# A change to a kernel

A Trainium2 kernel in raw Bass. Each change is traced through the code before it is run; then its result is given, and at the end why.

## The inputs

From the reference program:

~~~python
kernel_name = 'mk_rec_standalone_d1_rec_r8_f2e3e9'
_drawn_inputs = setup_inputs
def setup_inputs(seed: int=0):
    np.random.seed(seed)
    _w = jnp.asarray
    def _rec_inputs():
        import jax
        import jax.numpy as jnp
        _rk = jax.random.key(seed)
        r_sequence_ids = jax.random.randint(jax.random.fold_in(_rk, 1), (512, 200), 35, 109962, jnp.int32)
        return r_sequence_ids
    r_sequence_ids = _rec_inputs()
    def _L0_rec_setup():
        import jax, jax.numpy as jnp
        import numpy as np
        N_ITEMS = 12500
        HIDDEN = 512
        BATCH = 64
        SEQ = 200
        key = jax.random.key(seed)
        k1, k2, k3 = jax.random.split(key, 3)
        sequence_ids = jax.random.randint(k1, (BATCH, SEQ), 0, 13750, dtype=jnp.int64 if jax.config.jax_enable_x64 else jnp.int32)
        emb_table = jax.random.normal(k2, (N_ITEMS, HIDDEN), dtype=jnp.float32) * 0.02
        proj_w = jax.random.normal(k3, (HIDDEN, N_ITEMS), dtype=jnp.float32) * 0.02
        proj_b = jnp.zeros((N_ITEMS,), dtype=jnp.float32)
        return {'sequence_ids': sequence_ids, 'emb_table': emb_table, 'proj_w': proj_w, 'proj_b': proj_b}
    _L0_rec_all = _L0_rec_setup()
    _L0_rec_in = {k: v for k, v in _L0_rec_all.items() if k in ('emb_table', 'proj_w', 'proj_b')}
    del _L0_rec_all
    return {'r_sequence_ids': r_sequence_ids, 'L0_rec_emb_table': _L0_rec_in['emb_table'], 'L0_rec_proj_w': _L0_rec_in['proj_w'], 'L0_rec_proj_b': _L0_rec_in['proj_b']}
def setup_inputs(seed=0):
    import zlib
    import numpy as np
    out = dict(_drawn_inputs(seed))
    spreads = {'L0_rec_proj_b': (0.0, 0.1)}
    factors = {'L0_rec_emb_table': 2.919, 'L0_rec_proj_w': 2.915}
    for name, (base, spread) in spreads.items():
        noise = np.random.default_rng([zlib.crc32(name.encode()), seed]).standard_normal(out[name].shape)
        drawn = base * np.exp(spread * noise) if base else spread * noise
        out[name] = jnp.asarray(drawn.astype(out[name].dtype))
    for name, factor in factors.items():
        out[name] = (out[name] * factor).astype(out[name].dtype)
    return out
~~~

## The kernel

This version passes the check below.

~~~python
from contextlib import ExitStack
import concourse.bass as bass
from concourse import mybir
ALU = mybir.AluOpType
ACT = mybir.ActivationFunctionType
AX = mybir.AxisListType
F32 = mybir.dt.float32
F32R = mybir.dt.float32r
I32 = mybir.dt.int32
U32 = mybir.dt.uint32
P = 128
PAIR = 2
SLOTS = 8
HALF = SLOTS // 2
LEFT, RIGHT, ALL = range(HALF), range(HALF, SLOTS), range(SLOTS)
RING = 5
LOW = 32
def build_program(nc, ids_dram, table_dram, weight_dram, bias_dram, out_dram):
    users, seq = ids_dram.shape
    items, hidden = table_dram.shape
    tiles = users // P
    depth = hidden // P
    chunk = items // (RING * RING)
    steps = items // (chunk * RING)
    late = 2
    middle = steps - 2 - late
    assert chunk * RING * steps == items and chunk <= 512 and chunk % 2 == 0 and tiles == 4 and middle == 1
    first_rounds = (3, 2)
    late_rounds = 5
    assert max(first_rounds[0] + 1, late_rounds) * SLOTS <= seq
    with ExitStack() as ctx:
        def sb(name, shape, dt):
            return ctx.enter_context(nc.sbuf_tensor(name, shape, dt))
        def ps(name, shape):
            return ctx.enter_context(nc.psum_tensor(name, shape, F32))
        def sem(name):
            return ctx.enter_context(nc.semaphore(name))
        ids = sb("ids", [P, tiles, seq], I32)
        keys = sb("keys", [P, tiles, seq], F32)
        top = sb("top", [P, tiles, SLOTS], F32)
        pick = sb("pick", [P, tiles, 2, SLOTS], I32)
        keep = sb("keep", [P, tiles, 2, SLOTS], F32)
        first = sb("first", [P, 2, SLOTS], F32)
        count = sb("count", [P, tiles], F32)
        denom = sb("denom", [P, tiles], F32)
        share = sb("share", [P, tiles], F32)
        most = sb("most", [1, tiles], F32)
        within = sb("within", [1, tiles], F32)
        most_up = sb("most_up", [1, tiles], I32)
        halves = sb("halves", [1, tiles], I32)
        loops_up = sb("loops_up", [1, tiles], I32)
        loops = sb("loops", [1, tiles], I32)
        valid = ids[:, :, :].bitcast(F32)
        rows = sb("rows", [P, 2, SLOTS, hidden], F32)
        acc = sb("acc", [P, PAIR, 2, hidden], F32)
        diagonals = acc[:, 1, :, :].rearrange("p a n -> p (a n)").rearrange("p (k m) -> p k m", m=P)
        user_hi = sb("user_hi", [P, tiles, depth, P], F32R)
        user_lo = sb("user_lo", [P, tiles, depth, P], F32R)
        w_raw = sb("w_raw", [P, RING, depth, chunk], F32)
        w_hi = sb("w_hi", [P, RING, depth, chunk], F32R)
        w_lo = sb("w_lo", [P, RING, depth, chunk], F32R)
        out_sb = sb("out_sb", [P, RING, chunk], F32)
        bias_parts = sb("bias_parts", [P, steps, chunk], F32R)
        bias_flat = bias_parts[:, :, :].rearrange("p i n -> p (i n)")
        bias_raw = out_sb[:, :, :]
        pick_row = sb("pick_row", [P, RING, P], F32R)
        ident = sb("ident", [P, P], F32)
        share_diagonal = sb("share_diagonal", [P, P], F32)
        room = w_raw[:, RING - 1, :, :].rearrange("p k n -> p (k n)")
        ramp = room[:, 0:RING * P].bitcast(I32)
        pick_low = room[:, RING * P:2 * RING * P]
        ramp_sq = room[:, 2 * RING * P:(2 * RING + 1) * P].bitcast(I32)
        bias_wide = rows[:, 0, :, :].rearrange("p k n -> p (k n)")[:, 0:RING * chunk].rearrange(
            "p (j n) -> p j n", n=chunk)
        bias_row = rows[0:1, 1, :, :].rearrange("p k n -> p (k n)")[:, 0:RING * chunk]
        out_ps = [ps(f"out_ps{b}", [P, chunk]) for b in range(RING)]
        user_ps = [ps(f"user_ps{t}", [P, depth, P]) for t in range(PAIR)]
        count_ps = ps("count_ps", [P, tiles * P])
        ids_landed = sem("ids_landed")
        bias_landed = sem("bias_landed")
        ramps_made = sem("ramps_made")
        keys_made = sem("keys_made")
        counted = sem("counted")
        count_steps = sem("count_steps")
        bias_cleared = sem("bias_cleared")
        pick_row_steps = sem("pick_row_steps")
        ident_made = sem("ident_made")
        bias_rounded = sem("bias_rounded")
        counts_turned = sem("counts_turned")
        rounds_ready = sem("rounds_ready")
        sorted_steps = [sem(f"sorted_steps{q}") for q in range(tiles)]
        picks_ready = [[sem(f"picks_ready{q}_{h}") for h in range(2)] for q in range(tiles)]
        row_landed = [[[sem(f"row_landed{q}_{h}_{k}") for k in range(SLOTS)] for h in range(2)]
                      for q in range(tiles)]
        acc_cleared = sem("acc_cleared")
        diagonals_ready = sem("diagonals_ready")
        share_diagonal_ready = sem("share_diagonal_ready")
        rows_summed = sem("rows_summed")
        gathers_started = sem("gathers_started")
        rows_added = [sem(f"rows_added{q}") for q in range(tiles)]
        mean_steps = [sem(f"mean_steps{q}") for q in range(tiles)]
        mean_turned = [sem(f"mean_turned{q}") for q in range(tiles)]
        user_hi_ready = [sem(f"user_hi_ready{q}") for q in range(tiles)]
        user_lo_ready = [sem(f"user_lo_ready{q}") for q in range(tiles)]
        w_landed = [sem(f"w_landed{j}") for j in range(RING)]
        w_hi_ready = [sem(f"w_hi_ready{j}") for j in range(RING)]
        w_lo_ready = [sem(f"w_lo_ready{j}") for j in range(RING)]
        out_summed = [sem(f"out_summed{b}") for b in range(RING)]
        out_copied = [sem(f"out_copied{b}") for b in range(RING)]
        out_stored = [sem(f"out_stored{b}") for b in range(RING)]
        bias_row_landed = sem("bias_row_landed")
        spreads_started = sem("spreads_started")
        bias_wide_ready = [sem(f"bias_wide_ready{j}") for j in range(RING)]
        w_view = weight_dram.rearrange("(k p) n -> p k n", p=P)
        bias_view = bias_dram.rearrange("(i j n) -> j i n", j=RING, n=chunk)
        bias_line = bias_dram.rearrange("(o n) -> o n", o=1)
        block = ctx.enter_context(nc.Block())
        FIRST = ((0,), 0, 0, 0, 1)
        SECOND = ((0, 1), 1, 1, 1, 1)
        MIDDLE = ((0, 1), 3, 2, 2, 1)
        LATE = ((0, 1, 2), 3 + 2 * middle, 2 + middle, 2 + middle, 1)
        BACK_LATE = ((3,), 3 + 2 * middle + 3 * late, steps - 1, steps - 1, -1)
        BACK_MIDDLE = ((2, 3), 3 + 2 * middle + 4 * late, steps - 1 + late, steps - 1 - late, -1)
        BACK_FIRST = ((1, 2, 3), 5 + 4 * middle + 4 * late, 2 * steps - 2, 0, -1)
        all_uses = 4 * steps
        loads = steps - 1 + steps
        def place(leg, j, t):
            n = len(leg[0]) * j + t
            return n % RING, n // RING
        def place_first(leg, j, t):
            return j, t
        def uses(leg, i, before):
            return i * len(leg[0]) + (leg[1] + before)
        def columns(leg, i, j):
            return bass.ds(i * (leg[4] * RING * chunk) + (leg[3] * RING + j) * chunk, chunk)
        def half(q, r):
            return (r + (q == 3)) % 2
        least_halves = tuple(2 * n + 1 for n in first_rounds) + (2 * late_rounds - 1,) * (tiles - PAIR)
        def load_counts(engine):
            n_halves = [engine.value_load(halves[0:1, q:q + 1], min_val=least_halves[q],
                                          max_val=seq // HALF if q < PAIR else 2 * late_rounds)
                        for q in range(tiles)]
            n_doubles = [engine.value_load(loops[0:1, q:q + 1], min_val=(1, 2, 0, 0)[q],
                                           max_val=(seq // SLOTS + 1) // 2) for q in range(tiles)]
            return n_halves, n_doubles
        @block.sync
        def _(sp):
            sp.dma_start(ids[:, :, :], ids_dram.rearrange("(t p) s -> p t s", p=P)).then_inc(ids_landed, 16)
            sp.dma_start(bias_raw[0:RING], bias_view).then_inc(bias_landed, 16)
            sp.dma_start(bias_raw[LOW:LOW + RING], bias_view).then_inc(bias_landed, 16)
            after = ((0, 0, 0, 1), (0, 1, 0, 1), (0, 0, 0, 2), (0, 0, 6, 2), (1, 0, 0, 1))
            for j in range(RING):
                q, h, k, used = after[j]
                sp.wait_ge(row_landed[q][h][k], 16 * used)
                if j == RING - 1:
                    sp.wait_ge(ident_made, 1)
                    sp.wait_ge(pick_row_steps, 2)
                sp.dma_start(w_raw[:, j], w_view[:, :, columns(FIRST, 0, j)]).then_inc(w_landed[j], 16)
            def load(leg, i, j):
                n = i + leg[2]
                sp.wait_ge(w_hi_ready[j], n)
                sp.wait_ge(w_lo_ready[j], n)
                sp.dma_start(w_raw[:, j], w_view[:, :, columns(leg, i, j)]).then_inc(w_landed[j], 16)
            def load_bias(leg, i, m):
                if not (isinstance(m, int) and m == 0):
                    sp.wait_ge(bias_wide_ready[RING - 1], m)
                at = columns(leg, i, 0)
                sp.dma_start(bias_row, bias_line[:, bass.ds(at.start, RING * chunk)]).then_inc(bias_row_landed, 16)
            for leg, first_step, end in ((SECOND, 0, 1 + middle), (LATE, 0, late), (BACK_LATE, 1, late)):
                with sp.Fori(first_step, end) as i:
                    for j in range(RING):
                        load(leg, i, j)
            sp.wait_ge(mean_steps[tiles - 1], 1)
            load_bias(BACK_LATE, 0, 0)
            with sp.Fori(1, late) as i:
                load_bias(BACK_LATE, i, i)
            with sp.Fori(0, 2 + middle) as i:
                load_bias(BACK_MIDDLE, i, i + late)
                for j in range(RING):
                    load(BACK_MIDDLE, i, j)
        @block.gpsimd
        def _(pool):
            pool.iota(ramp_sq, [[-1, P]], base=0, channel_multiplier=1).then_inc(ramps_made, 1)
            pool.iota(ramp.rearrange("p (j m) -> p j m", m=P), [[-1, RING], [0, P]], base=0,
                      channel_multiplier=1).then_inc(ramps_made, 1)
            pool.memset(bias_parts[:, :, :].bitcast(F32), 0.0).then_inc(bias_cleared, 1)
            def gather(q, h, slots):
                for k in slots:
                    pool.indirect_dma_start(
                        rows[:, h, k, :], None, table_dram,
                        bass.IndirectOffsetOnAxis(pick[:, q, h, k:k + 1].bitcast(U32), 0),
                        bounds_check=items - 1, oob_is_err=False).then_inc(row_landed[q][h][k], 16)
            def start_round(q, h, used):
                pool.wait_ge(picks_ready[q][h], used + 1)
                pool.sem_inc(gathers_started, 1)
            for r in range(first_rounds[0]):
                start_round(0, r % 2, r // 2)
                gather(0, r % 2, ALL)
            pool.wait_ge(rounds_ready, 2)
            n_halves, n_doubles = load_counts(pool)
            with pool.Fori(0, n_doubles[0]) as d:
                start_round(0, 1, d + 1)
                gather(0, 1, LEFT)
                with pool.If(n_halves[0] > d * 4 + 7):
                    gather(0, 1, RIGHT)
                    with pool.If(n_halves[0] > d * 4 + 8):
                        start_round(0, 0, d + 2)
                        gather(0, 0, LEFT)
                        with pool.If(n_halves[0] > d * 4 + 9):
                            gather(0, 0, RIGHT)
            pool.wait_ge(rows_summed, first_rounds[0] * SLOTS)
            with pool.If(n_halves[0] > 2 * (first_rounds[0] + 1)):
                pool.wait_ge(rows_added[0], n_halves[0] * HALF)
                pool.sem_inc(gathers_started, 1)
            start_round(1, 0, 0)
            gather(1, 0, ALL)
            pool.wait_ge(rows_added[0], n_halves[0] * HALF)
            pool.sem_inc(gathers_started, 1)
            start_round(1, 1, 0)
            gather(1, 1, ALL)
            with pool.Fori(1, n_doubles[1]) as d:
                start_round(1, 0, d)
                gather(1, 0, LEFT)
                with pool.If(n_halves[1] > d * 4 + 1):
                    gather(1, 0, RIGHT)
                    with pool.If(n_halves[1] > d * 4 + 2):
                        start_round(1, 1, d)
                        gather(1, 1, LEFT)
                        with pool.If(n_halves[1] > d * 4 + 3):
                            gather(1, 1, RIGHT)
            pool.wait_ge(rows_added[1], n_halves[1] * HALF)
            pool.sem_inc(gathers_started, 1)
            def spread_bias(leg, i, m, last_leg, last):
                pool.wait_ge(bias_row_landed, m * 16 + 16)
                for j in range(RING):
                    if last_leg is None:
                        pool.wait_ge(mean_steps[tiles - 1], 1)
                    else:
                        width = len(last_leg[0])
                        b, before = place(last_leg, j, width - 1)
                        pool.wait_ge(out_copied[b], uses(last_leg, last, before + 2 - width))
                    pool.sem_inc(spreads_started, 1)
                    pool.partition_broadcast(bias_wide[:, j, :], bias_row[:, j * chunk:(j + 1) * chunk]
                                             ).then_inc(bias_wide_ready[j], 1)
            def rest(q):
                last = late_rounds - 1
                start_round(q, half(q, last), last // 2)
                gather(q, half(q, last), LEFT)
                with pool.If(n_halves[q] > 2 * last + 1):
                    gather(q, half(q, last), RIGHT)
                with pool.If(n_doubles[q] > 0):
                    with pool.Fori(0, n_doubles[q]) as d:
                        for r in (late_rounds, late_rounds + 1):
                            start_round(q, half(q, r), d + r // 2)
                            gather(q, half(q, r), ALL)
                    pool.wait_ge(rows_added[q], n_doubles[q] * (2 * SLOTS) + late_rounds * SLOTS)
                    pool.sem_inc(gathers_started, 1)
            with pool.Fori(0, (late_rounds - 1) // 2) as d:
                for r in range(2):
                    start_round(2, half(2, r), d)
                    gather(2, half(2, r), ALL)
            rest(2)
            pool.wait_ge(rows_added[2], (late_rounds - 1) * SLOTS)
            start_round(3, half(3, 0), 0)
            gather(3, half(3, 0), ALL)
            pool.wait_ge(rows_added[2], n_halves[2] * HALF)
            pool.sem_inc(gathers_started, 1)
            start_round(3, half(3, 1), 0)
            gather(3, half(3, 1), ALL)
            for r in range(2, late_rounds - 1):
                start_round(3, half(3, r), r // 2)
                gather(3, half(3, r), ALL)
            rest(3)
            spread_bias(BACK_LATE, 0, 0, None, None)
            with pool.Fori(1, late) as i:
                spread_bias(BACK_LATE, i, i, BACK_LATE, i)
            spread_bias(BACK_MIDDLE, 0, late, BACK_LATE, late)
            with pool.Fori(1, 2 + middle) as i:
                spread_bias(BACK_MIDDLE, i, i + late, BACK_MIDDLE, i)
        @block.tensor
        def _(pe):
            pe.wait_ge(counted, 2)
            pe.wait_ge(ident_made, 1)
            for q in range(tiles):
                mm = pe.matmul(count_ps[0:1, q * P:(q + 1) * P], count[:, q:q + 1], ident[:, :],
                               start=True, stop=True)
            mm.then_inc(counts_turned, 1)
            for r in range(first_rounds[0]):
                for n in ALL:
                    pe.wait_ge(row_landed[0][r % 2][n], 16 * (r // 2) + 16)
                    pe.wait_ge(diagonals_ready, r * SLOTS + n + 1)
                    for k in range(depth):
                        mm = pe.matmul(user_ps[0][:, k, :], rows[:, r % 2, n, k * P:(k + 1) * P], diagonals[:, n, :],
                                       start=(r == 0 and n == 0 and k == 0), stop=False)
                    mm.then_inc(rows_summed, 1)
            pe.wait_ge(share_diagonal_ready, 1)
            pe.wait_ge(mean_steps[0], 1)
            for k in range(depth):
                mm = pe.matmul(user_ps[0][:, k, :], acc[:, 0, 0, k * P:(k + 1) * P], share_diagonal[:, :],
                               start=False, stop=(k == depth - 1))
            mm.then_inc(mean_turned[0], 1)
            def turn_mean(q):
                pe.wait_ge(mean_steps[q], 2)
                for k in range(depth):
                    mm = pe.transpose(user_ps[q % PAIR][:, k, :], acc[:, q % PAIR, 0, k * P:(k + 1) * P], ident[:, :])
                mm.then_inc(mean_turned[q], 1)
            def user_parts_ready(q):
                pe.wait_ge(user_hi_ready[q], 1)
                pe.wait_ge(user_lo_ready[q], 1)
            def project(leg, i, j, t, b, before):
                forth, q = leg[4] > 0, leg[0][t]
                pe.wait_ge(w_hi_ready[j], i + (leg[2] + 1))
                pe.wait_ge(w_lo_ready[j], i + (leg[2] + 1))
                pe.wait_ge(out_copied[b], uses(leg, i, before) + 1)
                if forth:
                    at = bass.ds(i * chunk + leg[3] * chunk, chunk)
                    pe.matmul(out_ps[b][:, :], pick_row[:, j, :], bias_flat[:, at], start=True, stop=False)
                for k in range(depth):
                    hi, lo = user_hi[:, q, k, :], user_lo[:, q, k, :]
                    pe.matmul(out_ps[b][:, :], hi, w_hi[:, j, k, :], start=(not forth and k == 0), stop=False)
                    pe.matmul(out_ps[b][:, :], hi, w_lo[:, j, k, :], start=False, stop=False)
                    mm = pe.matmul(out_ps[b][:, :], lo, w_hi[:, j, k, :], start=False, stop=(k == depth - 1))
                mm.then_inc(out_summed[b], 1)
            def project_step(leg, i, turn=None):
                for j in range(RING):
                    if turn is not None and j == RING - 1:
                        turn_mean(turn)
                    for t in range(len(leg[0])):
                        project(leg, i, j, t, *place(leg, j, t))
            pe.wait_ge(bias_rounded, 3)
            pe.wait_ge(pick_row_steps, 2)
            user_parts_ready(0)
            for leg, t in ((FIRST, 0), (SECOND, 0), (SECOND, 1)):
                if t == 1:
                    turn_mean(1)
                    user_parts_ready(1)
                for j in range(RING):
                    project(leg, 0, j, t, *place_first(leg, j, t))
            project_step(MIDDLE, 0, turn=2)
            user_parts_ready(2)
            with pe.Fori(0, late - 1) as i:
                project_step(LATE, i)
            project_step(LATE, late - 1, turn=3)
            user_parts_ready(3)
            with pe.Fori(0, late) as i:
                project_step(BACK_LATE, i)
            with pe.Fori(0, 1 + middle) as i:
                project_step(BACK_MIDDLE, i)
            project_step(BACK_FIRST, 0)
        @block.scalar
        def _(act):
            for b in range(RING):
                act.sem_inc(out_copied[b], 1)
                act.sem_inc(out_stored[b], 16)
            def take_high(leg, i, j, where=place):
                if leg is None:
                    act.wait_ge(w_landed[j], 16)
                else:
                    act.wait_ge(w_landed[j], (i + (leg[2] + 1)) * 16 + 16)
                    b, before = where(leg, j, len(leg[0]) - 1)
                    act.wait_ge(out_summed[b], uses(leg, i, before) + 1)
                act.activation(w_hi[:, j], w_raw[:, j], ACT.Copy).then_inc(w_hi_ready[j], 1)
            def user_high(q):
                act.wait_ge(mean_turned[q], 1)
                act.activation(user_hi[:, q], user_ps[q % PAIR][:, :, :], ACT.Copy).then_inc(user_hi_ready[q], 1)
            def copy_out(leg, i, b, before):
                act.wait_ge(out_summed[b], uses(leg, i, before) + 1)
                act.wait_ge(out_stored[b], uses(leg, i, before) * 16 + 16)
                act.activation(out_sb[:, b, :], out_ps[b][:, :], ACT.Copy).then_inc(out_copied[b], 1)
            def store(leg, i, j, t, b, before):
                act.wait_ge(out_copied[b], uses(leg, i, before) + 2)
                q = leg[0][t]
                act.dma_start(out_dram[q * P:(q + 1) * P, columns(leg, i, j)], out_sb[:, b, :]
                              ).then_inc(out_stored[b], 16)
            def forth_step(leg, i, turned=None):
                width = len(leg[0])
                for j in range(RING):
                    if turned is not None and j == RING - 1:
                        user_high(turned)
                    for t in range(width):
                        if t == width - 1 and not (leg is LATE and turned is not None):
                            take_high(leg, i, j)
                        copy_out(leg, i, *place(leg, j, t))
                    for t in range(width):
                        store(leg, i, j, t, *place(leg, j, t))
            def back_step(leg, i, more=True):
                for j in range(RING):
                    if more:
                        take_high(leg, i, j)
                    for t in range(len(leg[0])):
                        store(leg, i, j, t, *place(leg, j, t))
            act.wait_ge(bias_cleared, 1)
            act.wait_ge(bias_landed, 32)
            for lo in (0, LOW):
                act.activation(bias_parts[lo:lo + RING], bias_raw[lo:lo + RING], ACT.Copy).then_inc(bias_rounded, 1)
            for j in range(RING):
                take_high(None, 0, j)
            act.wait_ge(bias_rounded, 3)
            user_high(0)
            for leg, t in ((FIRST, 0), (SECOND, 0), (SECOND, 1)):
                if t == 1:
                    user_high(1)
                for j in range(RING):
                    if t == len(leg[0]) - 1:
                        take_high(leg, 0, j, place_first)
                    copy_out(leg, 0, *place_first(leg, j, t))
                    if j > 0:
                        store(leg, 0, j - 1, t, *place_first(leg, j - 1, t))
                store(leg, 0, RING - 1, t, *place_first(leg, RING - 1, t))
            forth_step(MIDDLE, 0, turned=2)
            with act.Fori(0, late - 1) as i:
                forth_step(LATE, i)
            forth_step(LATE, late - 1, turned=3)
            with act.Fori(0, late) as i:
                back_step(BACK_LATE, i)
            with act.Fori(0, 1 + middle) as i:
                back_step(BACK_MIDDLE, i)
            back_step(BACK_FIRST, 0, more=False)
            for b in range(RING):
                act.wait_ge(out_stored[b], 16 * all_uses + 16)
        @block.vector
        def _(dve):
            taken = [[0] for _ in range(tiles)]
            ROUND_STEPS = 3
            def step(q, ins):
                taken[q][0] += 1
                ins.then_inc(sorted_steps[q], 1)
            def settled(q, base=0):
                dve.wait_ge(sorted_steps[q], base + taken[q][0])
            def refill(q, h, base=0):
                dve.tensor_scalar(pick[:, q, h, :], top[:, q, :], -1.0, float(items), ALU.mult, ALU.add
                                  ).then_inc(picks_ready[q][h], 1)
                step(q, dve.match_replace(keys[:, q, :], top[:, q, :], keys[:, q, :], 0.0))
                settled(q, base)
                step(q, dve.tensor_scalar(keep[:, q, h, :], pick[:, q, h, :], float(items), None, ALU.is_lt))
                step(q, dve.max(top[:, q, :], keys[:, q, :]))
            def first_refill(q, h):
                settled(q)
                step(q, dve.tensor_scalar(first[:, h, :], top[:, q, :], 1.0, None, ALU.max))
                settled(q)
                dve.tensor_scalar(pick[:, q, h, :], first[:, h, :], -1.0, float(items), ALU.mult, ALU.add
                                  ).then_inc(picks_ready[q][h], 1)
                step(q, dve.tensor_scalar(keep[:, q, h, :], top[:, q, :], 0.0, None, ALU.is_gt))
                step(q, dve.match_replace(keys[:, q, :], top[:, q, :], keys[:, q, :], 0.0))
                settled(q)
                step(q, dve.max(top[:, q, :], keys[:, q, :]))
            def add_rows(q, h, used, r, slots, between={}):
                for k in slots:
                    row, weight, total = rows[:, h, k, :], keep[:, q, h, k:k + 1], acc[:, q % PAIR, k % 2, :]
                    dve.wait_ge(row_landed[q][h][k], 16 * used + 16)
                    if isinstance(r, int) and r == 0 and k < 2:
                        dve.tensor_scalar(total, row, weight, None, ALU.mult).then_inc(rows_added[q], 1)
                    else:
                        dve.wait_ge(rows_added[q], SLOTS * r + k - 1)
                        dve.scalar_tensor_tensor(out=total, in0=row, scalar=weight, in1=total,
                                                 op0=ALU.mult, op1=ALU.add).then_inc(rows_added[q], 1)
                    for n, j in between.get(k, ()):
                        take_low(n, j)
            def end_round(q, h, r, used=None):
                dve.wait_ge(used or rows_added[q], SLOTS * r + SLOTS)
                settled(q, r * ROUND_STEPS)
                refill(q, h, r * ROUND_STEPS)
                taken[q][0] -= ROUND_STEPS
            def add_round(q, h, used, r, between={}):
                if isinstance(r, int) and r == 0:
                    settled(q)
                add_rows(q, h, used, r, ALL, between)
                end_round(q, h, r)
            def take_low(n, j):
                dve.wait_ge(w_hi_ready[j], n + 1)
                dve.tensor_tensor(w_lo[:, j], w_raw[:, j], w_hi[:, j].bitcast(F32), ALU.subtract
                                  ).then_inc(w_lo_ready[j], 1)
            def make_diagonals(r):
                settled(0, max(r - 1, 0) * ROUND_STEPS)
                for k in ALL:
                    if r > 0:
                        dve.wait_ge(rows_summed, SLOTS * (r - 1) + k + 1)
                    dve.tensor_scalar(diagonals[:, k, :], ident[:, :], keep[:, 0, r % 2, k:k + 1], share[:, 0:1],
                                      ALU.mult, ALU.mult).then_inc(diagonals_ready, 1)
            def mean(q):
                total = acc[:, q % PAIR, 0, :]
                dve.tensor_tensor(total, total, acc[:, q % PAIR, 1, :], ALU.add).then_inc(mean_steps[q], 1)
                dve.wait_ge(mean_steps[q], 1)
                dve.tensor_scalar(total, total, share[:, q:q + 1], None, ALU.mult).then_inc(mean_steps[q], 1)
            def user_low(q):
                dve.wait_ge(user_hi_ready[q], 1)
                dve.tensor_tensor(user_lo[:, q], user_ps[q % PAIR][:, :, :], user_hi[:, q].bitcast(F32), ALU.subtract
                                  ).then_inc(user_lo_ready[q], 1)
            dve.wait_ge(ids_landed, 16)
            for lot in (slice(0, 1), slice(1, tiles)):
                dve.tensor_scalar(keys[:, lot, :], ids[:, lot, :], -1.0, float(items), ALU.mult, ALU.add
                                  ).then_inc(keys_made, 1)
            dve.wait_ge(keys_made, 1)
            step(0, dve.max(top[:, 0, :], keys[:, 0, :]))
            dve.wait_ge(keys_made, 2)
            dve.tensor_scalar(valid, keys[:, :, :], 0.0, None, ALU.is_gt).then_inc(counted, 1)
            first_refill(0, 0)
            first_refill(0, 1)
            dve.tensor_reduce(count[:, :], valid, AX.X, ALU.add).then_inc(counted, 1)
            dve.wait_ge(ramps_made, 2)
            dve.tensor_scalar(ident[:, :], ramp_sq, 0.0, None, ALU.is_equal).then_inc(ident_made, 1)
            dve.wait_ge(counted, 2)
            dve.tensor_scalar(denom[:, :], count[:, :], 1.0, None, ALU.max).then_inc(count_steps, 1)
            dve.tensor_scalar(pick_low, ramp, float(LOW), None, ALU.is_equal).then_inc(pick_row_steps, 1)
            dve.wait_ge(count_steps, 1)
            dve.reciprocal(share[:, :], denom[:, :]).then_inc(count_steps, 1)
            dve.memset(acc[:, 0, :, :], 0.0).then_inc(acc_cleared, 1)
            dve.wait_ge(count_steps, 2)
            dve.wait_ge(ident_made, 1)
            make_diagonals(0)
            dve.wait_ge(pick_row_steps, 1)
            dve.scalar_tensor_tensor(out=pick_row[:, :, :].rearrange("p j m -> p (j m)"), in0=ramp, scalar=0.0,
                                     in1=pick_low, op0=ALU.is_equal, op1=ALU.add).then_inc(pick_row_steps, 1)
            dve.tensor_scalar(share_diagonal[:, :], ident[:, :], share[:, 0:1], None, ALU.mult
                              ).then_inc(share_diagonal_ready, 1)
            dve.wait_ge(counts_turned, 1)
            dve.tensor_reduce(most[:, :], count_ps[0:1, :].rearrange("o (q u) -> o q u", q=tiles), AX.X, ALU.max
                              ).then_inc(count_steps, 1)
            dve.wait_ge(count_steps, 3)
            others = slice(PAIR, tiles)
            least = [(n - 1) * HALF + 1.0 for n in least_halves]
            whole = float(late_rounds * SLOTS)
            for q in range(PAIR):
                dve.tensor_scalar(within[:, q:q + 1], most[:, q:q + 1], least[q], None, ALU.max).then_inc(count_steps, 1)
            dve.tensor_scalar(within[:, others], most[:, others], least[PAIR], whole, ALU.max, ALU.min
                              ).then_inc(count_steps, 1)
            dve.tensor_scalar(loops_up[:, others], most[:, others], whole, 2 * SLOTS - 1 - whole, ALU.max, ALU.add
                              ).then_inc(count_steps, 1)
            dve.wait_ge(count_steps, 7)
            dve.tensor_scalar(most_up[:, :], within[:, :], HALF - 1.0, None, ALU.add).then_inc(count_steps, 1)
            for q, before in ((0, first_rounds[0] * SLOTS), (1, 0)):
                dve.tensor_scalar(loops_up[:, q:q + 1], within[:, q:q + 1], 2 * SLOTS - 1.0 - before, None, ALU.add
                                  ).then_inc(count_steps, 1)
            dve.wait_ge(count_steps, 10)
            for to, up, part in ((halves, most_up, HALF), (loops, loops_up, 2 * SLOTS)):
                dve.tensor_scalar(to[:, :], up[:, :], part.bit_length() - 1, None, ALU.logical_shift_right
                                  ).then_inc(rounds_ready, 1)
            make_diagonals(1)
            end_round(0, 0, 0, rows_summed)
            step(1, dve.max(top[:, 1, :], keys[:, 1, :]))
            for r in range(2):
                settled(1)
                refill(1, r)
            dve.wait_ge(bias_rounded, 2)
            low = slice(LOW, LOW + RING)
            dve.tensor_tensor(bias_parts[low], bias_raw[low], bias_parts[low].bitcast(F32), ALU.subtract
                              ).then_inc(bias_rounded, 1)
            take_low(0, 0)
            make_diagonals(2)
            end_round(0, 1, 1, rows_summed)
            dve.wait_ge(rounds_ready, 2)
            n_halves, n_doubles = load_counts(dve)
            take_low(0, 1)
            take_low(0, 2)
            end_round(0, 0, 2, rows_summed)
            dve.sem_inc(rows_added[0], first_rounds[0] * SLOTS)
            dve.wait_ge(acc_cleared, 1)
            with dve.Fori(0, n_doubles[0]) as d:
                add_rows(0, 1, d + 1, d * 2 + 3, LEFT)
                with dve.If(n_halves[0] > d * 4 + 7):
                    add_rows(0, 1, d + 1, d * 2 + 3, RIGHT)
                    end_round(0, 1, d * 2 + 3)
                    with dve.If(n_halves[0] > d * 4 + 8):
                        add_rows(0, 0, d + 2, d * 2 + 4, LEFT)
                        with dve.If(n_halves[0] > d * 4 + 9):
                            add_rows(0, 0, d + 2, d * 2 + 4, RIGHT)
                            end_round(0, 0, d * 2 + 4)
            dve.wait_ge(rows_added[0], n_halves[0] * HALF)
            dve.tensor_tensor(acc[:, 0, 0, :], acc[:, 0, 0, :], acc[:, 0, 1, :], ALU.add).then_inc(mean_steps[0], 1)
            settled(1)
            add_rows(1, 0, 0, 0, range(0, 3))
            user_low(0)
            add_rows(1, 0, 0, 0, range(3, SLOTS), {3: [(0, 3)], 5: [(0, 4)], 7: [(1, 0)]})
            end_round(1, 0, 0)
            add_round(1, 1, 0, 1, {1: [(1, 1)], 3: [(1, 2)], 5: [(1, 3)], 7: [(1, 4)]})
            with dve.Fori(1, n_doubles[1]) as d:
                add_rows(1, 0, d, d * 2, LEFT)
                with dve.If(n_halves[1] > d * 4 + 1):
                    add_rows(1, 0, d, d * 2, RIGHT)
                    end_round(1, 0, d * 2)
                    with dve.If(n_halves[1] > d * 4 + 2):
                        add_rows(1, 1, d, d * 2 + 1, LEFT)
                        with dve.If(n_halves[1] > d * 4 + 3):
                            add_rows(1, 1, d, d * 2 + 1, RIGHT)
                            end_round(1, 1, d * 2 + 1)
            step(2, dve.max(top[:, 2, :], keys[:, 2, :]))
            for r in range(2):
                settled(2)
                refill(2, half(2, r))
            dve.wait_ge(rows_added[1], n_halves[1] * HALF)
            mean(1)
            user_low(1)
            def half_round(q, r, part):
                add_rows(q, half(q, r), r // 2, r, (LEFT, RIGHT)[part])
                if part == 1:
                    end_round(q, half(q, r), r)
            def rest(q):
                last = late_rounds - 1
                add_rows(q, half(q, last), last // 2, last, LEFT)
                with dve.If(n_halves[q] > 2 * last + 1):
                    add_rows(q, half(q, last), last // 2, last, RIGHT)
                    end_round(q, half(q, last), last)
                with dve.If(n_doubles[q] > 0):
                    with dve.Fori(0, n_doubles[q]) as d:
                        for r in (late_rounds, late_rounds + 1):
                            add_round(q, half(q, r), d + r // 2, d * 2 + r)
                dve.wait_ge(rows_added[q], last * SLOTS + HALF)
            for j in range(RING):
                if j < RING - 1:
                    half_round(2, j // 2, j % 2)
                take_low(2, j)
            step(3, dve.max(top[:, 3, :], keys[:, 3, :]))
            for r in range(2):
                settled(3)
                refill(3, half(3, r))
            for j in range(RING - 1):
                half_round(2, 2 + j // 2, j % 2)
                take_low(3, j)
            rest(2)
            mean(2)
            user_low(2)
            take_low(3, RING - 1)
            for j in range(RING):
                half_round(3, j // 2, j % 2)
                take_low(4, j)
            half_round(3, 2, 1)
            half_round(3, 3, 0)
            half_round(3, 3, 1)
            rest(3)
            mean(3)
            user_low(3)
            def add_bias(leg, i, m, j, b, before):
                dve.wait_ge(bias_wide_ready[j], m + 1)
                dve.wait_ge(out_stored[b], uses(leg, i, before) * 16 + 16)
                dve.wait_ge(out_summed[b], uses(leg, i, before) + 1)
                dve.tensor_tensor(out_sb[:, b, :], out_ps[b][:, :], bias_wide[:, j, :], ALU.add
                                  ).then_inc(out_copied[b], 1)
            def back_step(leg, i, m, more=True):
                for j in range(RING):
                    for t in range(len(leg[0])):
                        add_bias(leg, i, m, j, *place(leg, j, t))
                    if more:
                        take_low(i + (leg[2] + 1), j)
            with dve.Fori(0, late) as i:
                back_step(BACK_LATE, i, i)
            with dve.Fori(0, 1 + middle) as i:
                back_step(BACK_MIDDLE, i, i + late)
            back_step(BACK_FIRST, 0, steps - 1, more=False)
def kernel(r_sequence_ids, L0_rec_emb_table, L0_rec_proj_w, L0_rec_proj_b):
    import numpy as np
    import concourse.bacc as bacc
    from concourse.bass_utils import run_bass_kernel_spmd
    given = {"ids": r_sequence_ids, "table": L0_rec_emb_table, "weight": L0_rec_proj_w, "bias": L0_rec_proj_b}
    arrays = {f"{name}_dram": np.ascontiguousarray(a) for name, a in given.items()}
    nc = bacc.Bacc("TRN2", target_bir_lowering=False, num_devices=1)
    args = [nc.dram_tensor(name, a.shape, mybir.dt.from_np(a.dtype), kind="ExternalInput").ap()
            for name, a in arrays.items()]
    shape = (arrays["ids_dram"].shape[0], arrays["weight_dram"].shape[1])
    out = nc.dram_tensor("logits_dram", shape, F32, kind="ExternalOutput").ap()
    build_program(nc, *args, out)
    result = run_bass_kernel_spmd(nc, [arrays], core_ids=[0])
    return result.results[0]["logits_dram"]
~~~

## The check

Each version is built for the chip and then run in the instruction-level simulator with its race detector on. The run must end, and the outputs must be finite and agree with the reference within bounds. A version can fail by a data race, a semaphore race, a deadlock, NaN or inf, wrong values, a read of memory that it has not written, or a refusal by the build. The simulator fills memory that was never written with NaN and refuses most reads of bytes that still belong to an earlier tile.

## Change 1, to the kernel above

~~~diff
--- before.py
+++ after.py
@@ -22,9 +22,7 @@
     depth = hidden // P
     chunk = items // (RING * RING)
     steps = items // (chunk * RING)
-    late = 2
-    middle = steps - 2 - late
-    assert chunk * RING * steps == items and chunk <= 512 and chunk % 2 == 0 and tiles == 4 and middle == 1
+    assert chunk * RING * steps == items and chunk <= 512 and chunk % 2 == 0 and tiles == 4 and steps == 5
     first_rounds = (3, 2)
     late_rounds = 5
     assert max(first_rounds[0] + 1, late_rounds) * SLOTS <= seq
@@ -115,15 +113,18 @@
         bias_view = bias_dram.rearrange("(i j n) -> j i n", j=RING, n=chunk)
         bias_line = bias_dram.rearrange("(o n) -> o n", o=1)
         block = ctx.enter_context(nc.Block())
-        FIRST = ((0,), 0, 0, 0, 1)
-        SECOND = ((0, 1), 1, 1, 1, 1)
-        MIDDLE = ((0, 1), 3, 2, 2, 1)
-        LATE = ((0, 1, 2), 3 + 2 * middle, 2 + middle, 2 + middle, 1)
-        BACK_LATE = ((3,), 3 + 2 * middle + 3 * late, steps - 1, steps - 1, -1)
-        BACK_MIDDLE = ((2, 3), 3 + 2 * middle + 4 * late, steps - 1 + late, steps - 1 - late, -1)
-        BACK_FIRST = ((1, 2, 3), 5 + 4 * middle + 4 * late, 2 * steps - 2, 0, -1)
-        all_uses = 4 * steps
-        loads = steps - 1 + steps
+        FIRST = ((0,), 0, 0, 0)
+        SECOND = ((0, 1), 1, 1, 1)
+        THIRD = ((0, 1), 3, 2, 2)
+        FOURTH = ((0, 1), 5, 3, 3)
+        FOURTH_2 = ((2,), 7, 3, 3)
+        LAST = ((0, 1, 2), 8, 4, 4)
+        BACK_LAST = ((3,), 11, 4, 4)
+        BACK_FIRST = ((1, 2, 3), 12, 5, 0)
+        BACK_FOURTH = ((3,), 15, 6, 3)
+        BACK_PAIR = ((2, 3), 16, 7, 2)
+        FORTH = (FIRST, SECOND, THIRD, FOURTH, FOURTH_2, LAST)
+        all_uses = tiles * steps
         def place(leg, j, t):
             n = len(leg[0]) * j + t
             return n % RING, n // RING
@@ -132,7 +133,7 @@
         def uses(leg, i, before):
             return i * len(leg[0]) + (leg[1] + before)
         def columns(leg, i, j):
-            return bass.ds(i * (leg[4] * RING * chunk) + (leg[3] * RING + j) * chunk, chunk)
+            return bass.ds(i * (-RING * chunk) + (leg[3] * RING + j) * chunk, chunk)
         def half(q, r):
             return (r + (q == 3)) % 2
         least_halves = tuple(2 * n + 1 for n in first_rounds) + (2 * late_rounds - 1,) * (tiles - PAIR)
@@ -166,18 +167,28 @@
                     sp.wait_ge(bias_wide_ready[RING - 1], m)
                 at = columns(leg, i, 0)
                 sp.dma_start(bias_row, bias_line[:, bass.ds(at.start, RING * chunk)]).then_inc(bias_row_landed, 16)
-            for leg, first_step, end in ((SECOND, 0, 1 + middle), (LATE, 0, late), (BACK_LATE, 1, late)):
-                with sp.Fori(first_step, end) as i:
-                    for j in range(RING):
-                        load(leg, i, j)
-            sp.wait_ge(mean_steps[tiles - 1], 1)
-            load_bias(BACK_LATE, 0, 0)
-            with sp.Fori(1, late) as i:
-                load_bias(BACK_LATE, i, i)
-            with sp.Fori(0, 2 + middle) as i:
-                load_bias(BACK_MIDDLE, i, i + late)
-                for j in range(RING):
-                    load(BACK_MIDDLE, i, j)
+            for j in range(RING):
+                load(SECOND, 0, j)
+            sp.wait_ge(mean_steps[1], 1)
+            for j in range(RING):
+                load(THIRD, 0, j)
+            for j in range(RING):
+                sp.wait_ge(rows_added[2], 2 * SLOTS + j * HALF)
+                load(FOURTH, 0, j)
+            sp.wait_ge(mean_steps[2], 1)
+            for leg in (LAST, BACK_FIRST):
+                for j in range(RING):
+                    load(leg, 0, j)
+            sp.wait_ge(mean_steps[3], 1)
+            load_bias(BACK_LAST, 0, 0)
+            load_bias(BACK_FIRST, 0, 1)
+            for j in range(RING):
+                load(BACK_FOURTH, 0, j)
+            load_bias(BACK_FOURTH, 0, 2)
+            with sp.Fori(0, 2) as i:
+                for j in range(RING):
+                    load(BACK_PAIR, i, j)
+                load_bias(BACK_PAIR, i, i + 3)
         @block.gpsimd
         def _(pool):
             pool.iota(ramp_sq, [[-1, P]], base=0, channel_multiplier=1).then_inc(ramps_made, 1)
@@ -271,12 +282,12 @@
                 start_round(3, half(3, r), r // 2)
                 gather(3, half(3, r), ALL)
             rest(3)
-            spread_bias(BACK_LATE, 0, 0, None, None)
-            with pool.Fori(1, late) as i:
-                spread_bias(BACK_LATE, i, i, BACK_LATE, i)
-            spread_bias(BACK_MIDDLE, 0, late, BACK_LATE, late)
-            with pool.Fori(1, 2 + middle) as i:
-                spread_bias(BACK_MIDDLE, i, i + late, BACK_MIDDLE, i)
+            spread_bias(BACK_LAST, 0, 0, None, None)
+            spread_bias(BACK_FIRST, 0, 1, BACK_LAST, 1)
+            spread_bias(BACK_FOURTH, 0, 2, BACK_FIRST, 1)
+            spread_bias(BACK_PAIR, 0, 3, BACK_FOURTH, 1)
+            with pool.Fori(1, 2) as i:
+                spread_bias(BACK_PAIR, i, i + 3, BACK_PAIR, i)
         @block.tensor
         def _(pe):
             pe.wait_ge(counted, 2)
@@ -308,7 +319,7 @@
                 pe.wait_ge(user_hi_ready[q], 1)
                 pe.wait_ge(user_lo_ready[q], 1)
             def project(leg, i, j, t, b, before):
-                forth, q = leg[4] > 0, leg[0][t]
+                forth, q = leg in FORTH, leg[0][t]
                 pe.wait_ge(w_hi_ready[j], i + (leg[2] + 1))
                 pe.wait_ge(w_lo_ready[j], i + (leg[2] + 1))
                 pe.wait_ge(out_copied[b], uses(leg, i, before) + 1)
@@ -336,17 +347,16 @@
                     user_parts_ready(1)
                 for j in range(RING):
                     project(leg, 0, j, t, *place_first(leg, j, t))
-            project_step(MIDDLE, 0, turn=2)
+            project_step(THIRD, 0)
+            project_step(FOURTH, 0, turn=2)
             user_parts_ready(2)
-            with pe.Fori(0, late - 1) as i:
-                project_step(LATE, i)
-            project_step(LATE, late - 1, turn=3)
+            project_step(FOURTH_2, 0)
+            project_step(LAST, 0, turn=3)
             user_parts_ready(3)
-            with pe.Fori(0, late) as i:
-                project_step(BACK_LATE, i)
-            with pe.Fori(0, 1 + middle) as i:
-                project_step(BACK_MIDDLE, i)
-            project_step(BACK_FIRST, 0)
+            for leg in (BACK_LAST, BACK_FIRST, BACK_FOURTH):
+                project_step(leg, 0)
+            with pe.Fori(0, 2) as i:
+                project_step(BACK_PAIR, i)
         @block.scalar
         def _(act):
             for b in range(RING):
@@ -378,7 +388,7 @@
                     if turned is not None and j == RING - 1:
                         user_high(turned)
                     for t in range(width):
-                        if t == width - 1 and not (leg is LATE and turned is not None):
+                        if t == width - 1 and leg not in (FOURTH, LAST):
                             take_high(leg, i, j)
                         copy_out(leg, i, *place(leg, j, t))
                     for t in range(width):
@@ -394,9 +404,10 @@
             for lo in (0, LOW):
                 act.activation(bias_parts[lo:lo + RING], bias_raw[lo:lo + RING], ACT.Copy).then_inc(bias_rounded, 1)
             for j in range(RING):
+                if j == 3:
+                    user_high(0)
                 take_high(None, 0, j)
             act.wait_ge(bias_rounded, 3)
-            user_high(0)
             for leg, t in ((FIRST, 0), (SECOND, 0), (SECOND, 1)):
                 if t == 1:
                     user_high(1)
@@ -407,15 +418,13 @@
                     if j > 0:
                         store(leg, 0, j - 1, t, *place_first(leg, j - 1, t))
                 store(leg, 0, RING - 1, t, *place_first(leg, RING - 1, t))
-            forth_step(MIDDLE, 0, turned=2)
-            with act.Fori(0, late - 1) as i:
-                forth_step(LATE, i)
-            forth_step(LATE, late - 1, turned=3)
-            with act.Fori(0, late) as i:
-                back_step(BACK_LATE, i)
-            with act.Fori(0, 1 + middle) as i:
-                back_step(BACK_MIDDLE, i)
-            back_step(BACK_FIRST, 0, more=False)
+            forth_step(THIRD, 0)
+            forth_step(FOURTH, 0, turned=2)
+            forth_step(FOURTH_2, 0)
+            forth_step(LAST, 0, turned=3)
+            for leg in (BACK_LAST, BACK_FIRST, BACK_FOURTH, BACK_PAIR):
+                back_step(leg, 0)
+            back_step(BACK_PAIR, 1, more=False)
             for b in range(RING):
                 act.wait_ge(out_stored[b], 16 * all_uses + 16)
         @block.vector
@@ -567,10 +576,13 @@
                             end_round(0, 0, d * 2 + 4)
             dve.wait_ge(rows_added[0], n_halves[0] * HALF)
             dve.tensor_tensor(acc[:, 0, 0, :], acc[:, 0, 0, :], acc[:, 0, 1, :], ALU.add).then_inc(mean_steps[0], 1)
+            step(2, dve.max(top[:, 2, :], keys[:, 2, :]))
+            for r in range(2):
+                settled(2)
+                refill(2, half(2, r))
+            user_low(0)
             settled(1)
-            add_rows(1, 0, 0, 0, range(0, 3))
-            user_low(0)
-            add_rows(1, 0, 0, 0, range(3, SLOTS), {3: [(0, 3)], 5: [(0, 4)], 7: [(1, 0)]})
+            add_rows(1, 0, 0, 0, ALL, {1: [(0, 3)], 4: [(0, 4)], 7: [(1, 0)]})
             end_round(1, 0, 0)
             add_round(1, 1, 0, 1, {1: [(1, 1)], 3: [(1, 2)], 5: [(1, 3)], 7: [(1, 4)]})
             with dve.Fori(1, n_doubles[1]) as d:
@@ -583,10 +595,6 @@
                         with dve.If(n_halves[1] > d * 4 + 3):
                             add_rows(1, 1, d, d * 2 + 1, RIGHT)
                             end_round(1, 1, d * 2 + 1)
-            step(2, dve.max(top[:, 2, :], keys[:, 2, :]))
-            for r in range(2):
-                settled(2)
-                refill(2, half(2, r))
             dve.wait_ge(rows_added[1], n_halves[1] * HALF)
             mean(1)
             user_low(1)
@@ -613,13 +621,13 @@
             for r in range(2):
                 settled(3)
                 refill(3, half(3, r))
-            for j in range(RING - 1):
-                half_round(2, 2 + j // 2, j % 2)
+            for j in range(RING):
+                if j < RING - 1:
+                    half_round(2, 2 + j // 2, j % 2)
                 take_low(3, j)
             rest(2)
             mean(2)
             user_low(2)
-            take_low(3, RING - 1)
             for j in range(RING):
                 half_round(3, j // 2, j % 2)
                 take_low(4, j)
@@ -641,11 +649,11 @@
                         add_bias(leg, i, m, j, *place(leg, j, t))
                     if more:
                         take_low(i + (leg[2] + 1), j)
-            with dve.Fori(0, late) as i:
-                back_step(BACK_LATE, i, i)
-            with dve.Fori(0, 1 + middle) as i:
-                back_step(BACK_MIDDLE, i, i + late)
-            back_step(BACK_FIRST, 0, steps - 1, more=False)
+            back_step(BACK_LAST, 0, 0)
+            back_step(BACK_FIRST, 0, 1)
+            back_step(BACK_FOURTH, 0, 2)
+            back_step(BACK_PAIR, 0, 3)
+            back_step(BACK_PAIR, 1, 4, more=False)
 def kernel(r_sequence_ids, L0_rec_emb_table, L0_rec_proj_w, L0_rec_proj_b):
     import numpy as np
     import concourse.bacc as bacc
~~~

### Trace

1. The diff in order.
   - The assert now needs `steps == 5`.
   - The legs become ten tuples without a direction field, with `FORTH` as a membership list.
   - `columns` always steps by `-RING * chunk`.
   - sync: loads other than `BACK_PAIR`'s are unrolled, and they are gated by `mean_steps[1]`, `rows_added[2]`, `mean_steps[2]` and `mean_steps[3]`; bias loads interleave with weight loads.
   - gpsimd: `spread_bias` gets new legs.
   - tensor: new leg order; the turn of tile 2 moves into `FOURTH`.
   - scalar: `take_high` is skipped for `FOURTH` and `LAST`; `user_high(0)` sits before `take_high(None, 0, 3)`.
   - vector: tile 2's picks and `user_low(0)` move earlier, `take_low(3, 4)` moves before `rest(2)`, and the back legs are unrolled.

2. Coverage of the output. q0 takes blocks 0,1,2,3,4 in FIRST, SECOND, THIRD, FOURTH, LAST. q1 takes 1,2,3,4, then 0 in BACK_FIRST. q2 takes 3 (FOURTH_2), 4 (LAST), 0 (BACK_FIRST), 2 and 1 (BACK_PAIR). q3 takes 4,0,3,2,1. All 20 pairs occur once. BACK_PAIR starts at `leg[3]` 2 and i=1 gives block 1. Forward legs only have i=0, so the negative step never touches them.

3. Do the use counts join? Each leg has 5·width uses over 5 banks, so width per bank. Bases are 0,1,3,5,7,8,11,12,15,16, with widths 1,2,2,2,1,3,1,3,1,2, and BACK_PAIR i=1 starts at 18 and ends at 20. `all_uses` = 20, so the final wait of 336 equals the initial 16 plus 20 stores.

4. Weight counts. Nine loads hit each `w_landed[j]`: initial, SECOND, THIRD, FOURTH, LAST, BACK_FIRST, BACK_FOURTH and two of BACK_PAIR, total 144. `take_high` runs initially and after FIRST (waits 32), SECOND (48), THIRD (64), FOURTH_2 (80), BACK_LAST (96), BACK_FIRST (112), BACK_FOURTH (128) and BACK_PAIR 0 (144). That is nine. FOURTH and FOURTH_2 share `leg[2]` 3; LAST and BACK_LAST share 4. Each load waits for both splits of the preceding contents, so no two loads of one slot overlap.

5. Is `w_hi[j]` overwritten while FOURTH_2 needs it? FOURTH skips `take_high`; FOURTH_2 waits `out_summed[j]` for use 7, value 8. Matmuls complete in program order per the Trainium skill's TensorE page, so FOURTH's reads are over too. `take_low(4, j)` waits `w_hi_ready` 5, behind that same sum. Closed for both halves.

6. Can `user_high(0)` before slot 3 deadlock? It needs `mean_turned[0]`, hence `mean_steps[0]`. Vector before that runs `take_low(0, 0..2)`, whose highs precede the moved call. `take_low(0, 3)` comes only after `user_low(0)`. Sync's load of slot 4 waits for `row_landed[1][0][0]`; gpsimd reaches that gather after tile 0's sums, which need no slot 3 or 4. No cycle. `act.wait_ge(bias_rounded, 3)` still precedes any write to `out_sb`.

7. Tile 2's early picks. `keys_made` 2 was waited before `valid`, so `keys[:, 2]` is settled. `sorted_steps[2]` counts 1, then 4, then 7; the second `settled(2)` covers the first `keep`, and `end_round(2, ..., 0)` waits 7 before the second `keep` is read. The pick values wait untouched until gpsimd's tile 2 rounds. Nothing else writes those slices.

8. Does `user_low(0)` first, then `add_rows(1, ...)`, disturb `acc[:, 1]`, which aliases `diagonals`? `end_round(0, 0, 2, rows_summed)` waited 24, all diagonal matmuls. `settled(1)` remains ahead of `keep[:, 1]`. Low parts are taken at k=1, 4 and 7 in slot order (0,3), (0,4), (1,0). The last needs FIRST's sum on slot 0, which needs `user_lo_ready[0]` and low part 1 of slot 0, both earlier. Good.

9. Sync gates. THIRD waits `mean_steps[1]` 1; vector before `mean(1)` asks at most for `w_hi_ready` 2, served by SECOND. For FOURTH the waits are 16, 20, 24, 28, 32. Vector has 16 rows after the first loop; in the second it has 20 before `take_low(3, 0)`, 24 before slot 1, 28, 32 before slot 3, and still 32 for slot 4. Every gate is met before its consumer blocks.

10. Can `take_low(3, 4)` before `mean(2)` block? It needs the high part made at THIRD j=4. THIRD has no turn now on tensor or scalar, so that high part does not depend on `mean(2)`. The turn is at FOURTH j=4, and `take_low(3, 4)` precedes it. LAST's loads need `mean_steps[2]` 1, which vector passes before `take_low(4, 0)`. No ring. `turn_mean(2)` overwrites `user_ps[0]` after `mean_steps[2]`, later than the wait for `user_lo_ready[0]`.

11. Bias loads. Sync order is m=0, m=1, weights BACK_FOURTH, m=2, weights PAIR 0, m=3, weights PAIR 1, m=4. BACK_FOURTH's weights need splits 6, made in BACK_LAST with m=0. PAIR 0's need 7, made in BACK_FIRST with m=1, already loaded. PAIR 1's need 8, with m=2. Each load has its bias ahead of it.

12. Overwriting `bias_wide`. The spread waits are 13 after BACK_LAST (11+2), 14+before after BACK_FIRST (12+before+2), 17 after BACK_FOURTH (15+2) and 18+before after BACK_PAIR 0 (16+before+2). Each equals the initial 1 plus completed uses on the leg's last bank for that j. `bias_row` is rewritten only after the last slot's broadcast of the previous row. The first row still waits `mean_steps[3]`, after all reads of `rows`.

13. Names and operands: no `late`, `middle`, LATE or `leg[4]` use remains. `leg in FORTH` compares distinct integer tuples. Single-trip `Fori(1, 2)` loops existed before. No new operand kind appears, and memory and semaphores are unchanged.

14. Forecast: no fault found. The riskiest new access is the overwrite of `w_hi[:, j]` after the split fourth step. It is closed by `act.wait_ge(out_summed[b], uses(leg, i, before) + 1)` with FOURTH_2. The riskiest wait, the `rows_added[2]` gates, is met in time by the count in step 9.

Verdict before the run: it passes the check (chance of passing: 90 in 100).

### Result

The version passed the check.

## Why change 1 passed

A near version deadlocked:

~~~text
DeadlockException: Deadlock detected!
simulate(): machine quiescent with 14 timeline(s) still parked — deadlock:
  Core 0: DVE waits for ACT, ACT waits for SP, SP waits for DVE.
  The program has branches, so an instruction said to be still to come may never run.
  Core 0: DVE is stuck at I-3940 (TensorTensor, kernel.py:483): w_hi_ready2 (Sem220) is 3 and must be >= 4. ACT I-2787 (Activation, kernel.py:373) would add 1, but comes 1 instruction after I-2786, where ACT is stuck; 3 more instructions would add to it.
[cut]
~~~

From that version to this one (the hunks that bear on the fault; 10 others are left out):

~~~diff
--- before.py
+++ after.py
@@ -171,23 +172,22 @@
             sp.wait_ge(mean_steps[1], 1)
             for j in range(RING):
-                load(MIDDLE, 0, j)
-            for j in range(RING):
-                if j == 2:
-                    sp.wait_ge(mean_steps[2], 1)
-                load(LATE, 0, j)
-            with sp.Fori(1, late) as i:
-                for j in range(RING):
-                    load(LATE, i, j)
-            with sp.Fori(1, late) as i:
-                for j in range(RING):
-                    load(BACK_LATE, i, j)
-            sp.wait_ge(mean_steps[tiles - 1], 1)
-            load_bias(BACK_LATE, 0, 0)
-            with sp.Fori(1, late) as i:
-                load_bias(BACK_LATE, i, i)
-            with sp.Fori(0, 2 + middle) as i:
-                load_bias(BACK_MIDDLE, i, i + late)
-                for j in range(RING):
-                    load(BACK_MIDDLE, i, j)
+                load(THIRD, 0, j)
+            for j in range(RING):
+                sp.wait_ge(rows_added[2], 2 * SLOTS + j * HALF)
+                load(FOURTH, 0, j)
+            sp.wait_ge(mean_steps[2], 1)
+            for leg in (LAST, BACK_FIRST):
+                for j in range(RING):
+                    load(leg, 0, j)
+            sp.wait_ge(mean_steps[3], 1)
+            load_bias(BACK_LAST, 0, 0)
+            load_bias(BACK_FIRST, 0, 1)
+            for j in range(RING):
+                load(BACK_FOURTH, 0, j)
+            load_bias(BACK_FOURTH, 0, 2)
+            with sp.Fori(0, 2) as i:
+                for j in range(RING):
+                    load(BACK_PAIR, i, j)
+                load_bias(BACK_PAIR, i, i + 3)
         @block.gpsimd
         def _(pool):
~~~

The place most likely to break is sync's pacing of the fourth weight block, because vector takes its low parts before `mean(2)`. In the near version sync had `if j == 2: sp.wait_ge(mean_steps[2], 1)` inside the `LATE` loads. Vector stopped with `w_hi_ready2` at 3 and 4 needed, which is `take_low(3, 2)`. The fourth `take_high` on slot 2 needs `w_landed[2]` at (2 + 1) * 16 + 16 = 64, so it needs that fourth load (likely the wait at I-2786; the message names only the engine). Sync withheld the load until `mean(2)`, which vector issues after `take_low(3, 2)`. This is the printed ring DVE, ACT, SP, DVE.

Here the gate is `sp.wait_ge(rows_added[2], 2 * SLOTS + j * HALF)`: 16, 20, 24, 28, 32. Before `take_low(3, j)` vector has issued additions up to 20, 24, 28, 32, 32, so every gate can open. `sp.wait_ge(mean_steps[2], 1)` now stands after all five loads, before `LAST`, whose data vector first needs in `take_low(4, 0)`, after `mean(2)`. The rule comes from the code and the message: a load may not wait for an increment that, in the issuing engine's order, stands behind an instruction which needs that load.

On a chip. No chip run of this version is shown, and a pass in the simulator leaves that open.

The trace in hindsight. The forecast was right. Step 9 decided it: it recounted the five gates against the rows added before each `take_low(3, j)`, with the least slack at slot 4 (32 against 32). Step 10 closed the neighbouring risk: `take_low(3, 4)` now precedes `mean(2)`, which works because the `THIRD` step has no turn before its `take_high`. The recounts of uses (20, final wait 336), `w_landed` (144), `w_hi_ready`, the `spread_bias` waits and the block coverage agree with the code. The pass settles, for the simulator only, the doubts about the early `user_high(0)`, tile 2's early picks and the interleaved bias loads.

To carry over. When a load is gated on another engine's progress, list what that engine must receive from the load before it makes the awaited increment, and compare the gate's value with the increments already issued, slot by slot.
